# A change to a kernel

A Trainium2 kernel in Tile. Each change is traced through the code before it is run; then its result is given, and at the end why.

## The inputs

From the reference program:

~~~python
kernel_name = 'mk_adj_preln_d2_adj_1024_c7a37e'
def setup_inputs(seed: int = 0):
    np.random.seed(seed)
    _w = jnp.asarray
    def _rec_inputs():
        import jax
        import jax.numpy as jnp
        _gk = jax.random.key(seed)
        x = 7.22e-05 + 1 * jax.random.normal(jax.random.fold_in(_gk, 1), (2708, 1024), jnp.float32)
        _w = (1.0 + jnp.arange(2708, dtype=jnp.float32)) ** -0.5
        _w = _w / _w.mean()
        _pij = jnp.clip(0.0118168 * _w[:, None] * _w[None, :], 0.0, 1.0)
        _a = jax.random.uniform(jax.random.fold_in(_gk, 2), (2708, 2708)) < _pij
        adj = _a.astype(jnp.int32)
        return x, adj
    x, adj = _rec_inputs()
    def _L0_gnn_setup():
        import jax, jax.numpy as jnp
        import numpy as np
        N, D, O = (8192, 1024, 1024)
        key = jax.random.key(seed)
        ks = jax.random.split(key, 6)
        s = 1.0 / np.sqrt(D)
        x = jax.random.normal(ks[0], (N, D), dtype=jnp.float32)
        adj = jax.random.randint(ks[1], (N, N), 0, 2, dtype=jnp.int32)
        Wf = jax.random.normal(ks[2], (D, D), dtype=jnp.float32) * s
        Wg = jax.random.normal(ks[3], (D, D), dtype=jnp.float32) * s
        W = jax.random.normal(ks[4], (D, O), dtype=jnp.float32) * s
        bf = jnp.zeros((D,), dtype=jnp.float32)
        bg = jnp.zeros((D,), dtype=jnp.float32)
        bW = jnp.zeros((O,), dtype=jnp.float32)
        return {'x': x, 'adj': adj, 'Wf': Wf, 'bf': bf, 'Wg': Wg, 'bg': bg, 'W': W, 'bW': bW}
    _L0_gnn_all = _L0_gnn_setup()
    _L0_gnn_in = {k: v for k, v in _L0_gnn_all.items() if k in ('Wf', 'bf', 'Wg', 'bg', 'W', 'bW', )}
    del _L0_gnn_all
    def _L1_gnn_setup():
        import jax, jax.numpy as jnp
        import numpy as np
        N = 8192
        F_IN = 1024
        F_OUT = 1024
        ALPHA = 0.2
        NEG_INF = -9000000000000000.0
        key = jax.random.key(seed)
        k0, k1, k2, k3, k4 = jax.random.split(key, 5)
        input = jax.random.normal(k0, (N, F_IN), dtype=jnp.float32)
        W = jax.random.normal(k1, (F_IN, F_OUT), dtype=jnp.float32) * np.sqrt(2.0 / (F_IN + F_OUT)).astype(np.float32)
        a1 = jax.random.normal(k2, (F_OUT, 1), dtype=jnp.float32) * 0.05
        a2 = jax.random.normal(k3, (F_OUT, 1), dtype=jnp.float32) * 0.05
        adj = jax.random.randint(k4, (N, N), 0, 2, dtype=jnp.int32)
        return {'input': input, 'adj': adj, 'W': W, 'a1': a1, 'a2': a2}
    _L1_gnn_all = _L1_gnn_setup()
    _L1_gnn_in = {k: v for k, v in _L1_gnn_all.items() if k in ('W', 'a1', 'a2', )}
    del _L1_gnn_all
    return {
        "x": x,
        "adj": adj,
        "L0_gnn_Wf": _L0_gnn_in["Wf"],
        "L0_gnn_bf": _L0_gnn_in["bf"],
        "L0_gnn_Wg": _L0_gnn_in["Wg"],
        "L0_gnn_bg": _L0_gnn_in["bg"],
        "L0_gnn_W": _L0_gnn_in["W"],
        "L0_gnn_bW": _L0_gnn_in["bW"],
        "L1_gnn_W": _L1_gnn_in["W"],
        "L1_gnn_a1": _L1_gnn_in["a1"],
        "L1_gnn_a2": _L1_gnn_in["a2"],
    }
~~~

## The kernel

This version passes the check below. Parts that the changes do not touch are left out, as marked.

~~~python
from contextlib import ExitStack
import concourse.bass as bass
import concourse.tile as tile
from concourse import mybir
from concourse.masks import make_identity
from concourse._compat import with_exitstack
FP = mybir.dt.float32
BF = mybir.dt.bfloat16
I32 = mybir.dt.int32
AF = mybir.ActivationFunctionType
OP = mybir.AluOpType
AX = mybir.AxisListType
# ... lines 13 to 15 left out
P = 128
W = 512
B32 = 32
M1, M5, M6, M7, M3, M2, M4 = range(7)
BY_SCORES = (M1, M6, M5, M2, M7, M3, M4)
# ... lines 21 to 31 left out
        self.tc, self.nc, self.hold = tc, tc.nc, ()
# ... lines 33 to 51 left out
):
    nc = InOrder(tc)
    N, D = x.shape
    NC = D // P
    NH = NC // 2
    NP = N // W
    NM = P // 2
    NY = N - NP * W - P
    assert NP == 5 and 0 < NY <= B32 and NY % 2 == 0
    width = [W + NM, W + NM, W + NY, W, W]
    base = [sum(width[:p]) for p in range(NP)]
    F = W // P
    MONO, TINY = F * NP, F * NP + 1
    NT = TINY + 1
# ... lines 66 to 69 left out
    places.append([(slice(0, NM), base[0] + W), (slice(NM, P), base[1] + W)])
    places.append([(slice(B32 * g, B32 * g + NY), base[2] + W) for g in range(P // B32)])
    pieces = [[(t, P) for t in full(p)] + ([(MONO, NM), (MONO, NM), (TINY, NY)][p:p + 1] if p < 3 else [])
              for p in range(NP)]
    first_col = [sum(len(q) for q in pieces[:p]) for p in range(NP)]
    NCOL = sum(len(q) for q in pieces)
    HALF = first_col[1] + F
    col_of = {t: first_col[p] + i for p in reversed(range(NP)) for i, (t, _) in enumerate(pieces[p])}
    pairs = [(t, t + 1) for t in range(0, MONO, 2)]
    NQ = len(pairs)
    pair_of = {t: (t // 2, t % 2) for t in range(MONO)}
    LEFT = NQ
    units = pairs + [(MONO, TINY)]
# ... lines 83 to 91 stand in the diff
    dram = ctx.enter_context(tc.tile_pool(name="dram", bufs=1, space=bass.MemoryType.DRAM))
    def slot(name, shape=(P, WX), dt=FP):
        return slots.tile(list(shape), dt, tag="slot", name=name)
    def stream(name, shape=(P, D), dt=FP):
        return strm.tile(list(shape), dt, tag="strm", name=name)
    def in_16(o, i):
        n = o.shape[0]
        k = n // 16 * 16
        return [(o, i)] if n in (k, 1) or not k or i.shape[0] != n else [(o[:k], i[:k]), (o[k:], i[k:])]
    def load(o, i):
        for a, b in in_16(o, i):
            tc.keep_in_program_order(nc.sync.dma_start(a, b))
    def store(o, i):
        for a, b in in_16(o, i):
            nc.gpsimd.dma_start(a, b)
    def bank(name, shape=(P, W), dt=FP):
        return psum.tile(list(shape), dt, tag="bank", name=name)
    def both(name):
        return [gts.tile([P, NH * WX], FP, tag=f"gt{e}", name=f"{name}{e}") for e in range(2)]
    hs_d = [dram.tile([P, 8, NH, P], FP, name=f"hs_d{q}") for q in range(NQ)]
    NK = NQ // 2
    WH = W // 2
    hr_d = [dram.tile([P, 7, 2, 2, NK, WH], FP, name=f"hr{l}_d") for l in range(2)]
    hs2_d = [dram.tile([P, 7, 4, NK, WH], FP, name=f"hs2{l}_d") for l in range(2)]
    def rows_at(l, m, q):
        return hr_d[l][:, m, :, q % 2, q // 2]
    def as_blocks(t):
        return t.rearrange("p m (h c) -> p m h c", h=2) if len(t.shape) == 3 else t.rearrange("p (h c) -> p h c", h=2)
    hsl_d = dram.tile([P, 2, NH, P], FP, name="hsl_d")
    hgl_d = [dram.tile([P, 2, W + P], FP, name=f"hgl{l}_d") for l in range(2)]
    md_d = dram.tile([P, 7, NH, W], FP, name="md_d")
    wt_d = [dram.tile([P, 4, NH, W], FP, name=f"wt{l}_d") for l in range(2)]
    mk_d = [dram.tile([P, NQ + 1, 2, width[p]], BF, name=f"mk_d{p}") for p in range(NP)]
    r_d = [dram.tile([1, WX], FP, name=f"r_d{p}") for p in range(NP)]
    x1_d = [dram.tile([P if t < TINY else NY, D], FP, name=f"x1_d{t}") for t in range(NT)]
    ident = consts.tile([P, P], FP, name="ident")
    make_identity(nc, ident)
    eps = consts.tile([P, 1], FP, name="eps")
    nc.vector.memset(eps, EPS)
    ones = consts.tile([P, P], FP, name="ones")
    nc.vector.memset(ones, 1.0)
    tinyT = consts.tile([P, 2, NH, B32], FP, name="tinyT")
    carry = consts.tile([P, 2, NH, P], FP, name="carry")
    flip = [0]
    def copy(o, i):
        flip[0] ^= 1
        (nc.vector.tensor_copy if flip[0] else nc.scalar.copy)(o, i)
    later, credit = [], [0.0]
    ahead = [5]
    def put(us, go, fetch=None, takes_psum=False, ready=None):
        later.append([us, fetch, go, takes_psum, ready])
    def one():
        for it in later[:ahead[0]]:
            if it[1]:
                it[1]()
                it[1] = None
        us, _, go = later.pop(0)[:3]
        go()
        return us
    def behind(us, psum_free=False):
        credit[0] = min(credit[0] + us, 2 * us)
        while later and credit[0] > 0 and (psum_free or not later[0][3]) and (not later[0][4] or later[0][4]()):
            credit[0] -= one()
    def flush():
        while later:
            one()
    wab = [consts.tile([P, D], FP, name=f"wab{k}") for k in range(2)]
    def row_to_all(v, t):
        load(t, bass.AP(tensor=v.tensor, offset=v.offset, ap=[[0, P], [1, D]]))
        return t
    junk = consts.tile([P, W], BF, name="junk")
    def dot(o, a, b, more=0.0):
# ... lines 164 to 172 left out
    def spread(o, cols):
        at = 0
# ... lines 175 to 183 left out
    def columns_to_row(row, p, col):
        k = len(pieces[p])
        nc.gpsimd.dma_start(row[0:1, :W].rearrange("o (i p) -> p (o i)", p=P), col[:, :F])
        if k > F:
            n = pieces[p][F][1]
            nc.gpsimd.dma_start(row[0:1, W:W + n].rearrange("o n -> n o"), col[:n, F:k])
    def row_on_all(o, row, p, by=load):
        by(o[:, :width[p]], row[0:1, :width[p]].to_broadcast([P, width[p]]))
    def add(o, a, b):
        nc.vector.tensor_tensor(o, a, b, OP.add)
    def sub(o, a, b):
        nc.vector.tensor_tensor(o, a, b, OP.subtract)
# ... lines 196 to 216 left out
    def normalize(t, into=None):
        n = t[0].shape[0]
        if id(t) not in of_rows:
            moments(t)
        mv, rs = of_rows.pop(id(t))
        nc.vector.reciprocal(rs[:n, :1], rs[:n, :1])
        nc.vector.tensor_scalar(rs[:n, 1:], mv[:n, :1], rs[:n, :1], -1.0, op0=OP.mult, op1=OP.mult)
        for e in range(2):
            nc.scalar.activation((into or t)[e], t[e], AF.Relu, bias=rs[:n, 1:], scale=rs[:n, :1])
    def left_h(l, hm, ht):
        for e in range(2):
            store(hgl_d[l][:, e, :W], hm[e])
            for d in range(NH):
                g = slice(B32 * d, B32 * (d + 1))
                store(hgl_d[l][g, e, W:], ht[e][g, d * P:(d + 1) * P])
    def pair_h(l, q, ha, hb):
        n = P
        on = nc.vector
        if q >= NQ - F // 2:
            s1, s2, s3, s4 = (slot(f"g{i}")[:, :W] for i in range(4))
            for m, h in ((M1, ha[0]), (M2, hb[0]), (M4, hb[1])):
                store(rows_at(l, m, q), as_blocks(h))
            on.tensor_tensor(s1, ha[1], hb[1], OP.add)
            on.tensor_tensor(s2, s1, ha[0], OP.subtract)
            for m, h in ((M5, s1), (M6, s2)):
                store(rows_at(l, m, q), as_blocks(h))
            def rest():
                on.tensor_tensor(s4, hb[0], s2, OP.subtract)
                on.tensor_tensor(s3, ha[0], ha[1], OP.subtract)
                for m, h in ((M3, s4), (M7, s3)):
                    store(rows_at(l, m, q), as_blocks(h))
# ... lines 248 to 262 left out
    def sums_h():
# ... lines 264 to 271 left out
        def second(q, two):
            (a0, a1), (b0, b1) = ((t[:, 0], t[:, 1]) for t in two)
            sub(a0, b1, a0)
            sub(b0, b0, a0)
            store(rows_at(0, slice(M6, M7 + 1), q), as_blocks(two[0]))
            store(rows_at(0, M3, q), as_blocks(b0))
            store(rows_at(0, M5, q), as_blocks(b1))
            summed[0] += 1
        for q in range(NQ):
            two = []
            put(1.4, lambda q=q, two=two: first(q, two), lambda q=q, two=two: fetch(q, two))
            put(1.4, lambda q=q, two=two: second(q, two))
    BY_QUARTERS = (M2, M6, M7, M3, M4)
    made_quarters = {}
    def put_quarters(l, m, k):
        two = []
        def fetch():
            two.append(stream("hq", (P, 4, WH)))
            load(two[0], hr_d[l][:, m, :, :, k].rearrange("p h f c -> p (h f) c"))
        def go():
            a11, a12, a21, a22 = (two[0][:, i] for i in range(4))
            o = stream("hq2", (P, 4, WH))
            s1, s2, s3, s4 = (o[:, i] for i in range(4))
            add(s1, a21, a22)
            sub(s2, s1, a11)
            sub(s3, a11, a21)
            sub(s4, a12, s2)
            store(hs2_d[l][:, m, :, k], o)
            made_quarters[l, m] = made_quarters.get((l, m), 0) + 1
        put(1.7, go, fetch)
    def quarters_until(l, m):
        while made_quarters.get((l, m), 0) < NK:
            one()
# ... lines 305 to 307 left out
    r_ = consts.tile([P, NCOL], FP, name="r")
# ... lines 309 to 311 left out
        xs, hT = {}, {}
# ... lines 313 to 432 left out
        ps = bank("M_ps")
# ... lines 434 to 451 left out
    first_h = both("hT")
# ... lines 453 to 460 left out
    nc.hold = ("vector", "scalar")
# ... lines 462 to 486 left out
    while not turned_tiles.issuperset(t for t, _ in pieces[0]):
        one()
    picks = []
    for name, gs in (("pick_lo", (0, 1)), ("pick_hi", (0, 2, 3))):
        t = consts.tile([P, P], FP, name=name)
        cols = lambda g: ident[:, B32 * g:B32 * (g + 1)]
# ... lines 493 to 499 left out
    def accumulate(left, right, K, h, order, then, evict, name, prepare={}, rate=0.0, by_k=False, more={}, room=()):
        acc = {}
        at = {M1: "x", M2: "x", M5: "y", M3: "y", M6: "z", M7: "z", M4: "v" if by_k else "z"}
        for m in order:
            start = at[m] not in acc
            if start:
                acc[at[m]] = [bank(f"{name}{at[m]}{d}") for d in range(NH)]
            ps = [t[:, :h] for t in acc[at[m]]]
            whole = K - TAIL
            for k, d in ([(k, d) for k in range(whole) for d in range(NH)] + [(k, d) for d in range(NH) for k in range(whole, K)]
                         if by_k else [(k, d) for d in range(NH) for k in range(K)]):
                nc.tensor.matmul(ps[d], left(m, k, d), right(m, k), start=(start and k == 0), stop=(k == K - 1),
                                 skip_group_check=True)
                if by_k and d == NH - 1 and k < whole and (k % 3 == 2 or k == whole - 1):
                    behind(rate)
                if by_k and d == NH - 1 and k == K // 2 and (m, k) in more:
                    more[m, k]()
                if by_k and d == NH - 1 and k == whole - 1 and m in more:
                    more[m](ps)
                if k == K - 1:
                    evict[m](d, ps[d])
                    if not by_k:
                        behind(rate, m in room)
            if by_k:
                behind(rate)
            if m in prepare:
                prepare[m]()
            if m in then:
                then[m]()
    def in_pairs(name):
        return [slot(f"{name}_{g}", (P, 2, HX)) for g in range(2)]
# ... lines 531 to 561 stand in the diff
        L = {}
        def left(m, k, d):
            if m not in L:
                L.clear()
                if p == 0:
                    L[m] = [m_left.pop((m, k)) for k in range(NH)]
                else:
                    two = [stream(f"md{m}", (P, 2, W)) for _ in range(2)]
                    for g in range(2):
                        load(two[g], md_d[:, m, 2 * g:2 * g + 2, :])
# ... lines 572 to 579 stand in the diff
            for g in range(2):
                i = lambda t: t[g][:, :, :h]
                if m == M3:
                    sub(i(B[M5]), i(u2), i(B[M1]))
                elif m == M7:
                    sub(i(B[M6]), i(B[M3]), i(B[M5]))
                    sub(i(B[M7]), i(B[M3]), i(u2))
                else:
                    sub(i(B[M4]), i(B[M2]), i(B[M6]))
        ub = lambda d: u[:, d:d + 1]
        evict = {M1: lambda d, ps: nc.scalar.copy(part(m1, d), ps),
                 M5: lambda d, ps: add(part(m15, d), ps, part(m1, d)),
                 M2: lambda d, ps: nc.scalar.activation(part(B[M1], d), ps, AF.Identity, bias=ub(d)),
# ... lines 593 to 596 left out
        accumulate(left, right, NH, h, (M1, M2, M5, M6, M3, M7, M4), then, evict, "q",
                   {M1: second, M2: fourth, M3: lambda: sides(M3), M7: lambda: sides(M7), M4: lambda: sides(M4)},
                   rate=1.2 if p == 0 else 1.5, room=(M1, M2, M7, M4) if p == 0 else ())
# ... lines 600 to 648 left out
    def first_masks(p, step):
        fetch, convert, turn = makers[p]
        if step == 0:
            fetch(0)
            fetch(1)
        elif step == 1:
            convert(0)
        else:
            turn(0, 0)
            turn(0, 1)
# ... lines 659 to 667 left out
        for i, (_, n) in enumerate(pieces[p]):
# ... lines 669 to 675 left out
        for i, (_, n) in enumerate(pieces[p]):
            nc.vector.tensor_reduce(m[:n, i:i + 1], turned[i], AX.X, OP.max)
        return m
    def inverse_sums(p, acc):
        w = width[p]
        r = slot("rr")
        for o in range(0, w, w // 2):
            ps = bank("sum_ps")[:, :w // 2]
            nc.tensor.matmul(ps, ones, acc[:, o:o + w // 2], start=True, stop=True)
            nc.vector.reciprocal(r[:, o:o + w // 2], ps)
        return r
    exps, LAG = [0], 2
    def sums_until(n):
        while summed[0] < n:
            one()
    def exps_until(n):
        while exps[0] < n:
            one()
# ... lines 694 to 699 left out
    def aggregate(l, p, S, sm, then={}, rate=3.0):
# ... lines 701 to 703 left out
        lo, hi = slice(0, h), slice(h, w)
        T1 = [slot("T1", (P, 2, HX)) for _ in range((NQ + 1) // 2)]
        t1 = lambda q: T1[q // 2][:, q % 2, :h]
        wa_ = lambda q: S[pairs[q][0]]
        wb_ = lambda q: S[pairs[q][1]]
# ... lines 709 to 711 left out
        def second():
            exps_until(2 * NQ + 2 + LAG)
            for q in range(NQ):
                sub(wa_(q)[:, hi], wb_(q)[:, hi], wa_(q)[:, hi])
            for q in range(NQ):
                sub(wa_(q)[:, lo], wb_(q)[:, hi], t1(q))
        def fourth():
            for q in range(NQ):
                sub(wb_(q)[:, lo], wb_(q)[:, lo], wa_(q)[:, lo])
        hc = {}
        def left(m, q, d):
            k, f_ = q // 2, q % 2
            if (m, k) not in hc:
                hc[m, k] = stream("hc", (P, 4, WH))
                load(hc[m, k], hr_d[l][:, m, :, :, k].rearrange("p h f c -> p (h f) c"))
            return hc[m, k][:, d // 2 * 2 + f_, d % 2 * P:(d % 2 + 1) * P]
        def left_over(ps, e, s, start=False):
            two = stream("hl", (P, W + P))
            load(two, hgl_d[l][:, e])
            for d in range(NH):
                nc.tensor.matmul(ps[d], two[:, d * P:(d + 1) * P], S[MONO][:, s], start=start, stop=False,
                                 skip_group_check=True)
            for d in range(NH):
                g = slice(B32 * d, B32 * d + NY)
                nc.tensor.matmul(ps[d], two[g, W:], S[TINY][g, s], start=False, stop=start, skip_group_check=True)
        def into_m15():
            ps = [bank(f"gw{d}")[:, :h] for d in range(NH)]
            left_over(ps, 1, hi, True)
            for d in range(NH):
                add(get("m15", d), ps[d], get("m15", d))
        def right(m, q):
            if m == M5:
                return t1(q)
            s = wa_(q) if m in (M1, M6, M7) else wb_(q)
            return s[:, hi if m in (M3, M7) else lo]
        G = [None, None]
        tmp = {}
        part = lambda t, d: t[d // 2][:, d % 2, :h]
        def g(e, d, s):
            if G[0] is None:
                G[:] = both("gT")
            return G[e].rearrange("p (c i) -> p c i", c=NH)[:, d, s]
        def get(name, d):
            if name not in tmp:
                tmp[name] = in_pairs(name)
            return part(tmp[name], d)
# ... lines 758 to 765 left out
        if first:
            order, prepare = (M1, M2, M4, M5, M6, M3, M7), {M1: second, M2: fourth}
            evict[M4] = lambda d, ps: add(get("m14", d), ps, get("m1", d))
            evict[M7] = lambda d, ps: (add(g(1, d, hi), ps, get("m15", d)), add(g(1, d, lo), ps, get("m14", d)))
        inverse = []
        of = lambda e, s: G[e].rearrange("p (c i) -> p c i", c=NH)[:, :, s]
        by = lambda s, k: inverse[0][:, s].rearrange("p (o i) -> p o i", o=1).to_broadcast([P, NH, k])
        def scale():
            for e, s, k in ((0, slice(0, w), w), (1, hi, h)):
                nc.gpsimd.tensor_tensor(of(e, s), of(e, s), by(s, k), OP.mult)
        accumulate(left, right, NQ, h, order, then, evict, "g",
                   {**prepare, M3: lambda: inverse.append(inverse_sums(p, sm)), M7: scale}, rate=rate,
                   by_k=True, more={M2: lambda ps: left_over(ps, 0, lo), M3: lambda ps: left_over(ps, 0, hi),
# ... lines 779 to 784 stand in the diff
        t1 = slot("wT1")[:, :W]
        sub(t1, b12, b11)
        sub(b12, b22, b12)
        sub(b22, b22, t1)
        sub(b21, b21, b22)
        for i, s in enumerate((t1, b22, b12, b21)):
            store(wt_d[l][:, i, k, :], s)
    def load_W(l, m):
        ts = [stream("w", (P, 2, W)) for _ in range(2)]
        for g, t in enumerate(ts):
            if m in (M1, M2, M3):
                r, c = (2 * g * P, 0) if m == M1 else ((2 * g + NH) * P, 0 if m == M2 else W)
# ... lines 797 to 800 left out
    def project(l, p, G, finish, then={}, by_pair=False, rate=2.0):
# ... lines 802 to 823 left out
        def for_other(m, w_):
# ... lines 825 to 828 left out
            for k in range(NH):
                if other == MONO:
                    nc.tensor.matmul(ps, carry[:, e, k], w_[k], start=(start and k == 0), stop=(k == NH - 1),
                                     skip_group_check=True)
# ... lines 833 to 844 left out
        lefts = {0: [left_of(*todo[0])] if by_pair else [left_of(*t) for t in todo]}
        for j, group in enumerate([[t] for t in todo] if by_pair else [todo]):
            acc, tmp = {}, {}
            left = lefts.pop(j)
            for m in order:
# ... lines 850 to 853 left out
                for i, (ta, tb, _, _) in enumerate(group):
# ... lines 855 to 857 left out
                    for k in range(NH):
                        nc.tensor.matmul(ps, left[i][m][:, k, :], w_[k], start=(start and k == 0), stop=(k == NH - 1),
                                         skip_group_check=True)
# ... lines 861 to 881 left out
                    behind(rate)
                if other and m in (M1, M2, M5, M3):
                    for_other(m, w_)
                if m in then:
                    then.pop(m)()
                if by_pair and m == M6 and j + 1 < len(todo):
                    lefts[j + 1] = [left_of(*todo[j + 1])]
    wa = consts.tile([P, 2, NC], FP, name="wa")
    f = [consts.tile([P, n], FP, name=f"f{k}") for k, n in enumerate((NCOL, NT))]
    f2s = consts.tile([P, NT], FP, name="f2s")
    for k in range(2):
# ... lines 893 to 898 stand in the diff
                    row_to_all(a, wab[k2])
                ab.extend(halves(t) for t in wab)
            rows[l, k] = [load_rows(w_in[l], c, "w_rows") for c in (k, k + NH)]
        def go(l, k):
            two = rows.pop((l, k))
            if l == 1:
                for i, c in enumerate((k, k + NH)):
# ... lines 906 to 914 stand in the diff
    known = set()
    mx = [None] * NP
    def once(q, k):
        return NY if units[q][k] == TINY else P
    def raise_max(p, q, k, mk):
        w, n = width[p], once(q, k)
        if mx[p] is None:
            mx[p] = slot(f"mx{p}")
            nc.gpsimd.memset(mx[p], -2 * BIG)
        t = units[q][k]
        nc.vector.scalar_tensor_tensor(mx[p][:n, :w], mk[:n], f[1][:n, t:t + 1], mx[p][:n, :w], op0=OP.add, op1=OP.max)
# ... lines 926 to 930 left out
    def scores(p, B):
        w = width[p]
        h = w // 2
        lo, hi = slice(0, h), slice(h, w)
# ... lines 935 to 941 left out
        S = [None] * NT
        rates = (0.6, 1.0, 0.65, 0.65, 0.65)
        lefts = {}
        def product(q, m, ps, start):
            n, i = P, BY_SCORES.index(m)
            if i % 2 == 0:
                t = stream("As", (P, 2, NH, P))
                lefts[q] = t
                k = min(2, 7 - i)
                load(t[:, :k].rearrange("p m c j -> p (m c j)"),
                     hs_d[q][:, i:i + k].rearrange("p m c j -> p (m c j)"))
            for c in range(NH):
                nc.tensor.matmul(ps[:n, :h], lefts[q][:, i % 2, c, :n], B[m][c // 2][:, c % 2, :h],
                                 start=(start and c == 0), stop=(c == NH - 1), skip_group_check=True)
# ... lines 956 to 971 left out
        nc.hold = ("vector",)
        left_over = None
# ... lines 974 to 1011 left out
        sm, st = slot("Sa"), slot("Sb")
        S[MONO], S[TINY] = sm, st
        X, Y, Z = (bank(f"s{k}") for k in "xyz")
# ... lines 1015 to 1036 left out
        for s, pick in zip((lo, hi), picks):
            V = bank("sv")
# ... lines 1039 to 1043 left out
        nc.hold = ()
        return S, acc
    def softmax(p, S, m):
        w = width[p]
        mb, sm = slot("mb"), slot("sm")
# ... lines 1049 to 1063 left out
        return sm
    def shifts1(p, between=None):
        k, t0 = len(pieces[p]), first_col[p]
        top = column_max(p, mx[p], between)[:, :k]
        f1 = f[0][:, t0:t0 + k]
        z, m, c, d = (stats.tile([P, 5], FP, name=nm)[:, :k] for nm in ("z", "m1", "none", "m2"))
        nc.vector.tensor_add(z, f1, top)
        nc.vector.tensor_scalar(c, top, -BIG / 2, None, op0=OP.is_ge)
        nc.vector.tensor_scalar(d, top, -BIG / 2, -BIG, op0=OP.is_lt, op1=OP.mult)
        nc.vector.scalar_tensor_tensor(m, z, ALPHA, z, op0=OP.mult, op1=OP.max)
        nc.vector.tensor_mul(m, m, c)
        nc.vector.tensor_add(m, m, d)
# ... lines 1076 to 1082 stand in the diff
            c = t if k else col_of[t]
            dot(f[k][:, c:c + 1], done_rows[t], halves(wab[k]))
            if k == 1:
                nc.vector.tensor_scalar(f2s[:, t:t + 1], f[1][:, t:t + 1], ALPHA, None, op0=OP.mult)
            elif t == MONO:
                nc.gpsimd.dma_start(f[0][:NM, HALF:HALF + 1], f[0][NM:, c:c + 1])
        q, k = pair_of.get(t, (LEFT, t - MONO))
        mine = units[q]
        whole = all(s in done_rows for s in mine)
        if panel_of[t] == NP - 1:
            done_rows[t] = row_halves("h_last")
            normalize(xt, done_rows[t])
# ... lines 1095 to 1101 left out
            else:
                raise_later.pop()()
                dots(1)
                raise_it()
                put(1.6, lambda: dots(0))
                rest = []
                make = lambda: rest.append(pair_h(1, q, *(done_rows[s] for s in pairs[q])))
                if q == NQ - 1:
                    got["zm"] = shifts1(0, make)
                else:
                    make()
# ... lines 1113 to 1118 stand in the diff
            for p in range(NP):
                if generated[p] > q:
                    put_max(p, q)
        put(1.5, lambda: moments(xt))
        put(0.5, lambda: normalize(xt))
        put(1.6, lambda: dots(0))
        put(1.6, lambda: dots(1))
        if whole and q == LEFT:
            put(0.0, lambda: left_h(1, *(done_rows[s] for s in mine)))
            put(0.0, met)
# ... lines 1129 to 1134 stand in the diff
        return [t[:, e] for e in range(2)]
    def bias_of_W(o, n, k):
        return bass.AP(tensor=bw.tensor, offset=bw.offset + o, ap=[[0, n], [1, k]])
    def finish0(p):
        xs, seen = {}, {}
        def start(ts):
            for t in ts:
                if p == NP - 1:
                    first_mask[t] = load_mask(0, *pair_of[t])
                if t == TINY:
# ... lines 1145 to 1177 left out
    got = {}
    generated = [0] * NP
    before, spreaded = {}, []
    def scores_before():
        w = width[0]
        f1b = slot("f1b")
        def go(q, mk):
            n, t = P, pairs[q][0]
            before[t] = slot("P")
            s = before[t][:n, :w]
            nc.scalar.activation(s, f1b[:n, :w], AF.Identity, bias=f2s[:n, t:t + 1], scale=ALPHA)
            nc.vector.scalar_tensor_tensor(s, f1b[:n, :w], f[1][:n, t:t + 1], s, op0=OP.add, op1=OP.max)
            add(s, s, mk[0][:n, :w])
        spread(f1b, columns_of(0, f[0][:, first_col[0]:]))
        for q in range(NQ):
            if panel_of[pairs[q][0]] < NP - 1 and panel_of[pairs[q][1]] < NP - 1:
                mk = []
                put(1.8, lambda q=q, mk=mk: go(q, mk), lambda q=q, mk=mk: mk.append(load_mask(0, q, 0)))
    def take_max(p):
        got["m"] = column_max(p, got["acc"])
    def take_softmax(p):
        got["sm"] = softmax(p, got["S"], got["m"])
    B = project_q(0, {M1: lambda: first_masks(0, 0), M2: lambda: first_masks(0, 1), M7: lambda: first_masks(0, 2)})
    G = {}
    for p in range(NP):
        got["S"], got["acc"] = scores(p, B)
        generated[p] = NQ + 1
# ... lines 1205 to 1237 stand in the diff
        w = width[p]
        ub, vb1, sm = slot("ub"), slot("vb1"), slot("sm")
        def spreads():
            spread(ub, columns_of(p, z))
            spread(vb1, columns_of(p, m))
        if p == 0:
            mb = slot("mb")
            spread(mb, columns_of(p, shift))
        else:
            spreads()
        S = [None] * NT
# ... lines 1249 to 1280 left out
    def finish1(p):
# ... lines 1282 to 1293 left out
        def go(t, e, c):
# ... lines 1295 to 1297 left out
            if t == TINY:
                for ps, to in by_quarters(out, places[t][0][1], e):
                    store(to, xs[t][e][ps])
                return
            for ps, r in places[t]:
                store(out[r:r + ps.stop - ps.start, e * W:(e + 1) * W], xs[t][e][ps])
        return start, None, go
    def take_shifts(p):
        flush()
        got["zm"] = shifts1(p)
    def take_weights(p):
        got["P"] = weights1(p, *got["zm"])
    take_weights(0)
    for p in range(NP):
# ... lines 1312 to 1319 stand in the diff
_OUTS = [((2708, 1024), "float32")]
def kernel(**inputs):
    import numpy as _np
    import concourse.bacc as _bacc
    import concourse.tile as _tile
    from concourse import mybir as _mybir
    from concourse.bass_utils import run_bass_kernel_spmd as _run
    nc = _bacc.Bacc("TRN2", target_bir_lowering=False, num_devices=1)
    arrays, args = {}, []
    for name in _INS:
        a = _np.ascontiguousarray(inputs[name])
        arrays[f"in_{name}_dram"] = a
        args.append(nc.dram_tensor(f"in_{name}_dram", a.shape, _mybir.dt.from_np(a.dtype), kind="ExternalInput").ap())
    for i, (shape, dtype) in enumerate(_OUTS):
        dt = _mybir.dt.from_np(_np.dtype(dtype))
        args.append(nc.dram_tensor(f"out_{i}_dram", shape, dt, kind="ExternalOutput").ap())
# ... lines 1336 to 1338 left out
    got = tuple(r.results[0][f"out_{i}_dram"] for i in range(len(_OUTS)))
    return got[0]
~~~

## The check

Each version is built for the chip and then run in the instruction-level simulator with its race detector on. The run must end, and the outputs must be finite and agree with the reference within bounds. A version can fail by a data race, a semaphore race, a deadlock, NaN or inf, wrong values, a read of memory that it has not written, or a refusal by the build. The simulator fills memory that was never written with NaN and refuses most reads of bytes that still belong to an earlier tile. Tile gives a tile its slot at its first write; tiles of one tag take their slots in the order in which the code first writes them, while other ready work may be reordered; a deadlock over slots is found when the kernel is built. The race detector takes semaphore waits and drains, with what follows from them, as order. Queue order serves between TensorE's matmuls and transposes, except in the row-tile case below; on another engine it does not order a compute instruction's write after an earlier compute instruction's read, whatever the distance. It also counts as data races, when nothing orders them, two engines on one PSUM bank and 32-partition quadrant, reads included; two matmuls from different row tiles of one tiling mode into one bank and quadrant; and two Pool instructions in which different Q7 cores both read or both write the same 16 partitions, the cores being counted from each operand's start partition. A wait on an engine's compute instruction covers its earlier compute instructions. Most reads of SBUF or PSUM bytes last written under another tensor's name are refused, padding included.

## Change 1, to the kernel above

~~~diff
--- before.py
+++ after.py
@@ -83,9 +83,8 @@
     order_of_units = [(q, k) for k in range(2) for q in range(NQ)] + [(LEFT, 0), (LEFT, 1)]
     WX, HX = width[0], width[0] // 2
     consts = ctx.enter_context(tc.tile_pool(name="consts", bufs=1))
-    slots = ctx.enter_context(tc.tile_pool(name="slots", bufs=48))
+    slots = ctx.enter_context(tc.tile_pool(name="slots", bufs=53))
     strm = ctx.enter_context(tc.tile_pool(name="strm", bufs=10))
-    quarters = ctx.enter_context(tc.tile_pool(name="quarters", bufs=5))
     gts = ctx.enter_context(tc.tile_pool(name="gts", bufs=1))
     stats = ctx.enter_context(tc.tile_pool(name="stats", bufs=4))
     psum = ctx.enter_context(tc.tile_pool(name="psum", bufs=8, space=bass.MemoryType.PSUM))
@@ -531,31 +530,36 @@
     def project_q(p, then={}):
         w = width[p]
         h = w // 2
-        R = first_h if p == 0 else both("hT")
-        lo, hi = (t.rearrange("p (c i) -> p c i", c=NH) for t in R)
+        halved = lambda t: [t.rearrange("p (c i) -> p c i", c=NH)[:, 2 * g:2 * g + 2] for g in range(2)]
+        lo, hi = ((halved(t) for t in first_h) if p == 0 else
+                  ([stream("hT", (P, 2, WX)) for _ in range(2)] for _ in range(2)))
         o = 0
         for t, n in pieces[p]:
             if p == 0:
                 break
             for e, side in enumerate((lo, hi)):
-                s = side[:, :, o:o + n]
-                if t == TINY:
-                    nc.scalar.copy(s, tinyT[:, e, :, :NY])
-                elif t == MONO:
-                    load(s, hsl_d[:, e, :, NM:])
-                else:
-                    q, k = pair_of[t]
-                    load(s, hs_d[q][:, (BY_SCORES.index(M4 if k else M2) if e else 7 if k else BY_SCORES.index(M1))])
+                for g in range(2):
+                    s, cs = side[g][:, :, o:o + n], slice(2 * g, 2 * g + 2)
+                    if t == TINY:
+                        nc.scalar.copy(s, tinyT[:, e, cs, :NY])
+                    elif t == MONO:
+                        load(s, hsl_d[:, e, cs, NM:])
+                    else:
+                        q, k = pair_of[t]
+                        load(s, hs_d[q][:, (BY_SCORES.index(M4 if k else M2) if e else 7 if k else BY_SCORES.index(M1)), cs])
             o += n
         T1 = in_pairs("qT1")
+        lo_, hi_ = slice(0, h), slice(h, w)
         for g in range(2):
-            sub(T1[g][:, :, :h], lo[:, 2 * g:2 * g + 2, h:w], lo[:, 2 * g:2 * g + 2, :h])
-        sub(lo[:, :, h:w], hi[:, :, h:w], lo[:, :, h:w])
+            sub(T1[g][:, :, :h], lo[g][:, :, h:w], lo[g][:, :, :h])
+        for g in range(2):
+            sub(lo[g][:, :, h:w], hi[g][:, :, h:w], lo[g][:, :, h:w])
         def second():
             for g in range(2):
-                sub(lo[:, 2 * g:2 * g + 2, :h], hi[:, 2 * g:2 * g + 2, h:w], T1[g][:, :, :h])
+                sub(lo[g][:, :, :h], hi[g][:, :, h:w], T1[g][:, :, :h])
         def fourth():
-            sub(hi[:, :, :h], hi[:, :, :h], lo[:, :, :h])
+            for g in range(2):
+                sub(hi[g][:, :, :h], hi[g][:, :, :h], lo[g][:, :, :h])
         B = [in_pairs(f"B{m}") for m in range(7)]
         m1, m15, u2 = in_pairs("m1"), in_pairs("m15"), in_pairs("u2")
         part = lambda t, d: t[d // 2][:, d % 2, :h]
@@ -572,8 +576,8 @@
                     L[m] = [two[k // 2][:, k % 2] for k in range(NH)]
             return L[m][k][:, d * P:(d + 1) * P]
         def right(m, k):
-            return {M1: lo[:, k, :h], M2: hi[:, k, :h], M3: hi[:, k, h:w], M5: T1[k // 2][:, k % 2, :h],
-                    M6: lo[:, k, :h], M7: lo[:, k, h:w], M4: hi[:, k, :h]}[m]
+            t, s = {M1: (lo, lo_), M2: (hi, lo_), M3: (hi, hi_), M5: (T1, lo_), M6: (lo, lo_), M7: (lo, hi_), M4: (hi, lo_)}[m]
+            return t[k // 2][:, k % 2, s]
         def plus(o, a, bias, b):
             nc.vector.scalar_tensor_tensor(o, a, bias, b, op0=OP.add, op1=OP.add)
         def sides(m):
@@ -779,6 +783,165 @@
                                     M4: lambda ps: left_over(ps, 1, lo), (M7, NQ // 2): into_m15})
         nc.vector.tensor_tensor(of(1, lo), of(1, lo), by(lo, h), OP.mult)
         return [t.rearrange("p (c i) -> p c i", c=NH) for t in G]
+    def aggregate_quartered(l, p, S, sm, then={}, rate=3.0, fine=1.2):
+        w = width[p]
+        h = w // 2
+        hb = h // 2
+        lo, hi = slice(0, h), slice(h, w)
+        T1 = [slot("T1", (P, 2, HX)) for _ in range(NK)]
+        t1 = lambda q: T1[q // 2][:, q % 2, :h]
+        wa_ = lambda q: S[pairs[q][0]]
+        wb_ = lambda q: S[pairs[q][1]]
+        G = both("gT")
+        quad = lambda e, s: G[e].rearrange("p (c i) -> p c i", c=NH)[:, :, s]
+        exps_until(NQ)
+        for q in range(NQ):
+            sub(t1(q), wa_(q)[:, hi], wa_(q)[:, lo])
+        def operand(m, q):
+            if m in (M5, M4):
+                return t1(q)
+            s = wa_(q) if m in (M1, M6, M7) else wb_(q)
+            return s[:, hi if m in (M3, M7) else lo]
+        hc = {}
+        def left(m, q, d):
+            k, f_ = q // 2, q % 2
+            if (m, k) not in hc:
+                hc[m, k] = stream("hc", (P, 4, WH))
+                load(hc[m, k], hr_d[l][:, m, :, :, k].rearrange("p h f c -> p (h f) c"))
+            return hc[m, k][:, d // 2 * 2 + f_, d % 2 * P:(d % 2 + 1) * P]
+        def part_of(m, k, i):
+            f_, b = i
+            return operand(m, 2 * k + f_)[:, b * hb:(b + 1) * hb]
+        sums = {}
+        def quarter_sums(m):
+            for k in range(NK):
+                r11, r12, r21, r22 = (part_of(m, k, i) for i in ((0, 0), (0, 1), (1, 0), (1, 1)))
+                four = slot("quarter", (P, 4, WX // 4))
+                t = {n: four[:, i, :hb] for i, n in enumerate((M5, M6, M7, M4))}
+                sub(t[M5], r12, r11)
+                sub(t[M6], r22, t[M5])
+                sub(t[M7], r22, r12)
+                sub(t[M4], r21, t[M6])
+                sums[m, k] = t
+        def inner_right(m, n, k):
+            return sums[m, k][n] if n in sums[m, k] else part_of(m, k, {M1: (0, 0), M2: (1, 0), M3: (1, 1)}[n])
+        def product(m, n, ps, start):
+            quarters_until(l, m)
+            t = stream("hc2", (P, NK, WH))
+            if n in (M1, M2, M4):
+                load(t, hr_d[l][:, m, int(n == M4), int(n != M1)])
+            else:
+                load(t, hs2_d[l][:, m, {M5: 0, M6: 1, M7: 2, M3: 3}[n]])
+            for k in range(NK):
+                for d in range(2):
+                    nc.tensor.matmul(ps[:, d], t[:, k, d * P:(d + 1) * P], inner_right(m, n, k),
+                                     start=(start and k == 0 and d == 0), stop=(k == NK - 1), skip_group_check=True)
+            behind(fine)
+        def bank2(name):
+            return bank(name)[:, :2 * hb].rearrange("p (d i) -> p d i", d=2)
+        lefts = {}
+        def left_over(ps, e, s, a, b, start=False):
+            if e not in lefts:
+                lefts.clear()
+                lefts[e] = stream("hl", (P, W + P))
+                load(lefts[e], hgl_d[l][:, e])
+            two = lefts[e]
+            cols = slice(s.start + b * hb, s.start + (b + 1) * hb)
+            for d in range(2):
+                c = 2 * a + d
+                nc.tensor.matmul(ps[:, d], two[:, c * P:(c + 1) * P], S[MONO][:, cols], start=(start and d == 0), stop=False,
+                                 skip_group_check=True)
+            for d in range(2):
+                c = 2 * a + d
+                g = slice(B32 * c, B32 * c + NY)
+                nc.tensor.matmul(ps[:, d], two[g, W:], S[TINY][g, cols], start=False, stop=start, skip_group_check=True)
+        def first_sums():
+            exps_until(2 * NQ + 2 + LAG)
+            quarter_sums(M2)
+        def second():
+            for q in range(NQ):
+                sub(wa_(q)[:, lo], wb_(q)[:, hi], t1(q))
+            for q in range(NQ):
+                sub(wa_(q)[:, hi], wb_(q)[:, hi], wa_(q)[:, hi])
+        def fourth():
+            for q in range(NQ):
+                sub(t1(q), wb_(q)[:, lo], wa_(q)[:, lo])
+        def first_product(d, ps):
+            nc.scalar.copy(quad(0, lo)[:, d], ps)
+            nc.scalar.copy(quad(1, lo)[:, d], ps)
+        accumulate(left, operand, NQ, h, (M1, M5), then,
+                   {M1: first_product, M5: lambda d, ps: add(quad(0, hi)[:, d], ps, quad(0, lo)[:, d])}, "g",
+                   {M5: second}, rate=rate, by_k=True, more={(M5, NQ // 2): first_sums})
+        inverse = []
+        by = lambda s, c, k: inverse[0][:, s].rearrange("p (o i) -> p o i", o=1).to_broadcast([P, c, k])
+        def scale():
+            for t, s, k in ((quad(0, slice(0, w)), slice(0, w), w), (quad(1, hi), hi, h)):
+                nc.gpsimd.tensor_tensor(t, t, by(s, NH, k), OP.mult)
+        place = {M2: [(0, lo)], M6: [(0, hi), (1, lo)], M7: [(1, hi), (1, lo)], M3: [(0, hi)], M4: [(1, lo)]}
+        more_of = {M2: (0, lo), M3: (0, hi), M4: (1, lo)}
+        def into_place(m, V, r):
+            for e, s in place[m]:
+                o = quad(e, s)[:, 2 * r:2 * r + 2]
+                add(o, V[r][:, :, :h], o)
+        def corner():
+            for a in range(2):
+                for b in range(2):
+                    ps = bank2("gu")
+                    left_over(ps, 1, hi, a, b, True)
+                    at = lambda e: quad(e, slice(h + b * hb, h + (b + 1) * hb))[:, 2 * a:2 * a + 2]
+                    add(at(1), ps, at(0))
+        before_next = {M2: lambda: (fourth(), quarter_sums(M6)), M6: lambda: quarter_sums(M7),
+                       M7: lambda: quarter_sums(M3), M3: lambda: quarter_sums(M4)}
+        left_out = None
+        for m in BY_QUARTERS:
+            V = in_pairs("V")
+            c11, c12 = (V[0][:, :, b * hb:(b + 1) * hb] for b in range(2))
+            c21, c22 = (V[1][:, :, b * hb:(b + 1) * hb] for b in range(2))
+            X = bank2("gx")
+            product(m, M1, X, True)
+            nc.scalar.copy(c21, X)
+            if left_out:
+                left_out()
+            Z = bank2("gz")
+            product(m, M6, Z, True)
+            add(c12, Z, c21)
+            Y = bank2("gy")
+            product(m, M5, Y, True)
+            add(c22, Y, c21)
+            if m == M7:
+                corner()
+            if m in before_next:
+                before_next[m]()
+            product(m, M2, X, False)
+            if m in more_of:
+                left_over(X, *more_of[m], 0, 0)
+                ps = bank2("gu")
+                left_over(ps, *more_of[m], 1, 1, True)
+                add(c22, ps, c22)
+            nc.scalar.copy(c11, X)
+            product(m, M7, Z, False)
+            add(c22, Z, c22)
+            product(m, M3, Y, False)
+            if m in more_of:
+                left_over(Y, *more_of[m], 0, 1)
+            add(c12, Y, c12)
+            into_place(m, V, 0)
+            def left_out(m=m, V=V, Z=Z, c21=c21):
+                product(m, M4, Z, False)
+                if m in more_of:
+                    left_over(Z, *more_of[m], 1, 0)
+                add(c21, Z, c21)
+                into_place(m, V, 1)
+                if m == M3:
+                    scale()
+            if m == M6:
+                inverse.append(inverse_sums(p, sm))
+            if m in then:
+                then[m]()
+        left_out()
+        o = quad(1, lo)
+        nc.vector.tensor_tensor(o, o, by(lo, NH, h), OP.mult)
+        return [t.rearrange("p (c i) -> p c i", c=NH) for t in G]
     w_in = [w0, w1]
     def right_of_W(l, k, los, his):
         b11, b12, b21, b22 = los[:, :W], los[:, W:], his[:, :W], his[:, W:]
@@ -893,6 +1056,7 @@
         nc.vector.memset(f[k], 0.0)
     def prepare_W():
         ab, rows = [], {}
+        todo_W[0] = 2 * NH
         def fetch(l, k):
             if l == 1 and not ab:
                 for k2, a in enumerate((a1, a2)):
@@ -906,9 +1070,14 @@
                     for j in range(2):
                         dot(wa[:, j, c:c + 1], halves(two[i]), ab[j])
             right_of_W(l, k, *two)
+            todo_W[0] -= 1
         for l in range(2):
             for k in range(NH):
                 put(2.7 if l == 0 else 8.0, lambda l=l, k=k: go(l, k), lambda l=l, k=k: fetch(l, k))
+    todo_W = [0]
+    def flush_W():
+        while todo_W[0]:
+            one()
     def spread_wa():
         for k in range(2):
             spread(wab[k], [wa[:, k, c:c + 1] for c in range(NC)])
@@ -1076,7 +1245,7 @@
         sub(z, f1, m)
         nc.vector.scalar_tensor_tensor(c, f1, ALPHA, m, op0=OP.mult, op1=OP.subtract)
         return z, c, m
-    done_rows, first_mask, raise_later = {}, {}, []
+    done_rows, first_mask, raise_later, quads_met = {}, {}, [], {}
     def rows_done(t, xt):
         done_rows[t] = xt
         def dots(k):
@@ -1113,6 +1282,9 @@
                 rest[0]()
                 for p in range(1, NP):
                     put_max(p, q)
+                if q == NQ - 1:
+                    for m in BY_QUARTERS:
+                        put_quarters(1, m, q // 2)
             return
         def met():
             known.add(q)
@@ -1129,6 +1301,10 @@
         elif whole:
             put(2.7, lambda: pair_h(1, q, *(done_rows[s] for s in pairs[q])))
             put(0.0, met)
+            quads_met[q // 2] = quads_met.get(q // 2, 0) + 1
+            if quads_met[q // 2] == 2:
+                for m in BY_QUARTERS:
+                    put_quarters(1, m, q // 2)
     def halves_of_tiny(name):
         t = slot(name)[:, :2 * P].rearrange("p (e j) -> p e j", e=2)
         nc.gpsimd.memset(t, 0.0)
@@ -1205,33 +1381,31 @@
         ahead[0] = 2
         S = got["S"]
         hooks = {M1: lambda p=p: take_max(p), M2: lambda p=p: take_softmax(p)}
+        masks = {m: lambda i=i, p=p: first_masks(p + 1, i) for i, m in enumerate((M6, M3, M7) if p == 0 else (M1, M5, M7))}
         if p == 0:
+            for t in range(1, NP):
+                columns_to_row(r_d[t], t, r_[:, first_col[t]:])
             hooks[M1] = lambda: (take_max(0), sums_until(3))
             sums_h()
+            B = project_q(1, hooks)
+            ahead[0] = 1
+            G[0] = aggregate(0, 0, S, got["sm"], {M4: lambda: sums_until(NQ), M5: prepare_W, **masks})
+            ahead[0] = 2
+            for m in BY_QUARTERS:
+                for k in range(NK):
+                    put_quarters(0, m, k)
+            continue
+        if p == 1:
+            flush_W()
+            spread_wa()
+        nc.hold = ("vector",)
+        project(0, p - 1, G.pop(p - 1), finish0(p - 1), hooks)
+        nc.hold = ()
+        if p == NP - 1:
+            scores_before()
+        G[p] = aggregate_quartered(0, p, S, got["sm"])
         if p + 1 < NP:
-            B = project_q(p + 1, hooks)
-        else:
-            nc.hold = ("vector",)
-            project(0, p - 1, G.pop(p - 1), finish0(p - 1), hooks)
-            nc.hold = ()
-            scores_before()
-        then = {M4: lambda: sums_until(NQ), M5: prepare_W} if p == 0 else {}
-        ahead[0] = 1 if p == 0 else 2
-        if p == NP - 2:
-            then[M2] = lambda: first_masks(NP - 1, 0)
-            then[M6] = lambda: first_masks(NP - 1, 1)
-            then[M7] = lambda: first_masks(NP - 1, 2)
-        G[p] = aggregate(0, p, S, got["sm"], then)
-        if p == 0:
-            flush()
-            ahead[0] = 2
-            for s in range(1, NP):
-                columns_to_row(r_d[s], s, r_[:, first_col[s]:])
-            spread_wa()
-        if p < NP - 2:
-            project(0, p, G.pop(p), finish0(p), {M1: lambda p=p: first_masks(p + 1, 0),
-                                                 M5: lambda p=p: first_masks(p + 1, 1),
-                                                 M7: lambda p=p: first_masks(p + 1, 2)})
+            B = project_q(p + 1, masks)
     flush()
     project(0, NP - 1, G.pop(NP - 1), finish0(NP - 1), by_pair=True, rate=0.0)
     def weights1(p, z, m, shift):
@@ -1312,8 +1486,8 @@
         S, sm = got["P"]
         then = {}
         if p + 1 < NP:
-            then = {M3: lambda p=p: take_shifts(p + 1), M7: lambda p=p: take_weights(p + 1)}
-        g = aggregate(1, p, S, sm, then, rate=4.0)
+            then = dict(zip((M7, M3) if p else (M3, M7), (lambda p=p: take_shifts(p + 1), lambda p=p: take_weights(p + 1))))
+        g = (aggregate_quartered if p else aggregate)(1, p, S, sm, then, rate=4.0)
         project(1, p, g, finish1(p), by_pair=(p == NP - 1), rate=1.7)
 _INS = ["x", "adj", "L0_gnn_Wf", "L0_gnn_bf", "L0_gnn_Wg", "L0_gnn_bg", "L0_gnn_W", "L0_gnn_bW",
         "L1_gnn_W", "L1_gnn_a1", "L1_gnn_a2"]
~~~

### Trace

1. The hunks, in order.
- Pools: `slots` goes from 48 to 53 bufs; pool `quarters` (5 bufs) is removed.
- `project_q`: for p > 0, `lo`/`hi` become four "strm" tiles `(P, 2, WX)` instead of `both("hT")`; loads and subs are split by g.
- `right`: re-indexed as `t[k // 2][:, k % 2, s]`.
- New `aggregate_quartered`: tags "slot", "strm", "gt0/gt1", "bank"; reads `hr_d`, `hs2_d`, `hgl_d`.
- `todo_W`, `flush_W`: a counter over 8 deferred items.
- `rows_done`: `put_quarters(1, ...)` through `quads_met` and at `q == NQ - 1`.
- Layer-0 loop: reordered; `masks` hooks; `columns_to_row` moved earlier.
- Layer-1 loop: quartered for p > 0, hooks at M7 and M3.

2. Constants. D = 1024, NC = 8, NH = 4, NP = 5, NY = 2708 − 2560 − 128 = 20. width = [576, 576, 532, 512, 512], WX = 576, HX = 288, NQ = 10, NK = 5, WH = 256. hb = 144, 133, 128, 128 for p = 1..4.

3. SBUF. Does the stream tile grow? `(P, NK, WH)` fp32 is 5120 B, `(P, 2, WX)` is 4608 B; the passing maximum among printed tiles is 4096 B. Sum per partition: slots 53 × 2304 = 122112; strm 10 × 5120 = 51200; gts 2 × 9216 = 18432; printed consts: ident 512, ones 512, tinyT 1024, carry 4096, wab 8192, junk 1024, picks 1024, small ones under 1000, together about 17400. Total about 209150 B against ≈208 KiB = 212992 B, so about 3800 B remain for `stats` and the unprinted constants. Growth: slots +11520, strm +10240; the removed pool has no printed user. The printed sum fits.

4. Slot shapes. `four` is (P, 4, 144) fp32 = 2304 B, equal to a slot. `V[r]` is (P, 2, 288) per `in_pairs`; `c12` spans b*hb..2*hb = 144..288 at p = 1, in bounds. All four quadrants of V are written (`c21`, `c12`, `c22`, `c11`) before `into_place` reads `V[r][:, :, :h]`, and 2*hb = h for 288, 266, 256.

5. `project_q` indices. `right` for M5 gives `T1[k // 2][:, k % 2, :h]`, for M7 `lo[k // 2][:, k % 2, h:w]`, as before. Stream pressure: four hT tiles live through the call, plus two `md` tiles per m: six of ten, leaving four for deferred fetches at `ahead[0] = 2`.

6. PSUM written-bits in `product`. X, Y, Z each take a bank, 2*hb ≤ 288 fp32 ≤ 512. `start=(start and k == 0 and d == 0)` sets first_mm once; d = 1 finds its bits clear and overwrites, the idiom that the Trainium skill page "PSUM — Partial Sum Buffer" gives for disjoint columns in one bank. Later `product(m, M2, X, False)` accumulates onto set bits, after the synchronised read `nc.scalar.copy(c21, X)`. At p = 2 the d = 1 output starts at column 133, a 4-byte-aligned fp32 address. Banks of the loop over m, hooks apart: X, Y, Z, the previous Z, "gu", "sum_ps".

7. Algebra of the inner level. s1 = a21 + a22, s2 = s1 − a11, s3 = a11 − a21, s4 = a12 − s2 are stored at 0..3; `{M5: 0, M6: 1, M7: 2, M3: 3}` picks them in that order. `hr_d[l][:, m, int(n == M4), int(n != M1)]` gives a11, a12, a22 for M1, M2, M4. Right sides: t5 = r12 − r11, t6 = r22 − t5, t7 = r22 − r12, t4 = r21 − t6. Then c11 = M1 + M2, c12 = M1 + M6 + M5 + M3, c22 = M1 + M5 + M6 + M7, c21 = M1 + M6 + M7 + M4: the Winograd form with the sign folded into t4. The outer `place` table yields the same four sums, and `corner()` writes the left-over product `ps` plus `at(0)` into `at(1)` at m == M7, after M6 was added by the deferred `left_out` and before M3. Values agree.

8. Operands overwritten in place. `second` runs as `prepare[M5]`, after M1 and M5 consumed `wa lo` and `t1`. `fourth` overwrites `t1` at M2, for `operand(M4)`. `scale()` runs in `left_out(M3)`, after `quad(0, ·)` and `quad(1, hi)` are final and after `inverse_sums` at M6; M4 touches only `(1, lo)`. The order holds.

9. Tag gt. With bufs=1, `G = both("gT")` at panel p needs G[p−1] released; `project(0, p - 1, G.pop(p - 1), ...)` precedes it, and `project_q(p + 1)` no longer takes gt. `first_h` is consumed in `project_q(0)` before `aggregate(0, 0)` writes. No cycle on this tag.

10. Deferred counters. `put_quarters(0, m, k)` is queued 25 times after `aggregate(0, 0)`, where `sums_until(NQ)` has stored all rows. For l = 1: `quads_met` reaches 2 for k = 0..3 (q = 0..7), and q = 9 queues k = 4; five per m. `todo_W = [0]` is defined before `prepare_W` is called, and `flush_W` counts 8 down.

11. `left_over`, the TINY matmuls. The passing form writes `ps[d]`, a separate bank per d, with `g = slice(B32 * d, B32 * d + NY)`: each row tile has its own bank. The new form writes `ps[:, d]`, two column ranges of one `bank2` tile. Running `left_over(X, 0, lo, 0, 0)` at p = 1, m = M2:
- d = 0: c = 0, g = 0:20, `two[0:20, W:]` and `S[TINY][0:20, cols]`, output columns 0..144 of X, 128 partitions (`two[g, W:]` is P wide).
- d = 1: c = 1, g = 32:52, output columns 144..288 of the same bank, the same 128 partitions.
With a = 1 the pair starts at partitions 64 and 96. Both have K = 20 and write 128 partitions, so one tiling mode; the Trainium skill page "TensorE: Matmul & The Clock Gate" states that the row tile follows the operands' start partition and that such matmuls run concurrently.

12. Does anything order the two? They are adjacent on the TensorE queue, with no instruction of another engine, wait or drain between them; their columns are disjoint and both inputs are already loaded for d = 0. Queue order is all that stands between them, and the check excludes it across row tiles. The Trainium skill page "PSUM — Partial Sum Buffer" states that different row tiles may not access one bank at the same time and that software must synchronise them. `skip_group_check=True` adds no wait. This is a bank-and-quadrant conflict on all four quadrants, first at p = 1, m = M2, and again in every `left_over` and `corner` call.

13. Slot count. At the peak: S tiles 22, T1 5, two sets of `quarter` 10, two V sets 4, `sm`, `rr`, then in layer 1 the next panel's S from `take_weights` and the `mx` slots, against 53. The bodies of `weights1` and the mask makers are left out, so the peak cannot be totalled.

14. Weighing. Space fits by the printed sum with under 4 KiB to spare; a slot deadlock at build is not shown by the printed lines. Values and written-bits close in steps 6 to 8. The conflict of steps 11 and 12 is present on every schedule, since two row tiles write one `bank2` tile back to back. The forecast is a data race at the TINY matmuls of the first `left_over` in `aggregate_quartered`.

Verdict before the run: it fails with a data race (chance of passing: 14 in 100).

### Result

The version failed with a data race.

~~~text
PsumBankConflict: PSUM bank conflict (core 0): PE WRITE(gx_5483) and the earlier PE WRITE(gx_5483) both use PSUM bank 7, partitions 0-31, and nothing orders them: the earlier instruction is PE instruction #1826 and engine PE is only synchronized with PE instructions through #1793. PSUM collision: two Tensor Engine matmuls from different row tiles (stationary operands at SBUF partitions 0 and 32, tiling mode 32x128) write the same PSUM bank quadrant (partitions 0-127 and 0-127) without ordering. The PE array runs different row tiles of one tiling mode concurrently; on trn2 this is NRT error 1004 (PSUM_COLLISION) at 4 or more fp32 columns per matmul and silently wrong sums at 1-2 columns.
Prior Instruction I-5592 :  PE Matmult out=[dt.float32@gx_5483_set:[[512, 128], [1, 144]]] in=[dt.float32@Sb_4876_set:[[576, 20], [1, 144]], dt.float32@hl_5588_set+512:[[640, 20], [1, 128]]] start_tensor_calc=False stop_tensor_calc=False tile_size=(32, 128) tile_position=(0, 0) 
Current Instruction I-5593 :  PE Matmult out=[dt.float32@gx_5483_set+144:[[512, 128], [1, 144]]] in=[dt.float32@Sb_4876_set+18432:[[576, 20], [1, 144]], dt.float32@hl_5588_set+20992:[[640, 20], [1, 128]]] start_tensor_calc=False stop_tensor_calc=False tile_size=(32, 128) tile_position=(32, 0)  update:S[PE_49]+=4
~~~

## Trying a fix

Steps 11 and 12 found it: in `gx_5483`, bank 7, I-5592 is d = 0 at row tile 0 and I-5593, at +144 columns, is d = 1 at row tile 32. Keeping every TINY matmul of `aggregate_quartered` in row tile 0 lets queue order serve.

~~~diff
--- before.py
+++ after.py
@@ -844,6 +844,8 @@
             if e not in lefts:
                 lefts.clear()
-                lefts[e] = stream("hl", (P, W + P))
-                load(lefts[e], hgl_d[l][:, e])
+                lefts[e] = stream("hl", (P, 2 * W))
+                load(lefts[e][:, :W], hgl_d[l][:, e, :W])
+                for c in range(NH):
+                    load(lefts[e][:B32, W + c * P:W + (c + 1) * P], hgl_d[l][B32 * c:B32 * (c + 1), e, W:])
             two = lefts[e]
             cols = slice(s.start + b * hb, s.start + (b + 1) * hb)
@@ -854,6 +856,6 @@
             for d in range(2):
                 c = 2 * a + d
-                g = slice(B32 * c, B32 * c + NY)
-                nc.tensor.matmul(ps[:, d], two[g, W:], S[TINY][g, cols], start=False, stop=start, skip_group_check=True)
+                nc.tensor.matmul(ps[:, d], two[:NY, W + c * P:W + (c + 1) * P], S[TINY][:NY, cols], start=False, stop=start,
+                                 skip_group_check=True)
         def first_sums():
             exps_until(2 * NQ + 2 + LAG)
~~~

All four TINY blocks now start at partition 0, so one row tile writes each bank. The passing `aggregate` sums each block from its own group of `S[TINY]`, so group 0 must hold the same weights. The `hl` tile takes 4096 B, below the 5120 B of `hc2`, and the number of stream tiles stays. No bank is added. A later fault, in the quartered panels or in layer 1, may have been hidden; that is the main risk. Chance of passing: 76 in 100.

The patched version passed the check.

The pass confirms that one row tile of the 32x128 mode per bank closes the conflict, and that group 0 of `S[TINY]` serves all four blocks; the patched version was not run on a chip. The 128-row matmuls that write the same banks are of another tiling mode. The lines that fill `S[TINY]` are left out, so that group 0 holds the same weights as the others rests on the pass and not on printed code. It cures the fault. It leaves groups 1 to 3 of `S[TINY]` unused in `aggregate_quartered`, and takes four more loads per "hl" tile. No other printed place needs mending.

## Why change 1 failed

Two TensorE matmuls from different row tiles of one tiling mode may not write one PSUM bank and quadrant without ordering, even in disjoint columns. The passing `aggregate` was protected because `ps[d]` gives each row tile its own bank. By the message, trn2 reports error 1004 at 4 or more fp32 columns (not run).

The trace in hindsight. The forecast before the run was right, and steps 11 and 12 decided it.

Steps 3 and 13 rested on left-out lines (`stats`, unprinted constants, mask makers, `weights1`). The failing run reached simulation, so the build had accepted space and slots. That run stopped at the race; the values of steps 7 and 8 were first compared with the reference in the patched version, which passed. No second fault showed.

To carry over. When a change packs several matmul outputs into column ranges of one PSUM tile, list the start partition of the operands of each short-K matmul that writes it. Two row tiles of one tiling mode need separate banks, separate quadrants of a bank, or a wait or an explicit drain between them, even with disjoint columns; otherwise bring the operands to one row tile.
